# A change to a kernel

A Trainium2 kernel in Tile for eight cores. Each change is traced through the code before it is run; then its result is given, and at the end why.

## The reference

~~~python
import numpy as np
import jax
import jax.numpy as jnp
def _softmax(x, axis=-1):
    return jax.nn.softmax(x, axis=axis)
def _gelu(x):
    return jax.nn.gelu(x, approximate=True)
def _silu(x):
    return jax.nn.silu(x)
def _sigmoid(x):
    return jax.nn.sigmoid(x)
def _layernorm(x, axis=-1, eps=1e-05):
    m = jnp.mean(x, axis=axis, keepdims=True)
    v = jnp.var(x, axis=axis, keepdims=True)
    return (x - m) / jnp.sqrt(v + eps)
def _scatter_add(tgt, idx, src, axis=0):
    return tgt.at[idx].add(src)
def _segment_sum(src, seg, n):
    return jax.ops.segment_sum(src, seg, n)
kernel_name = 'mk_macaron_d1_jaxref_r8_658e68'
def setup_float32(seed: int=0):
    np.random.seed(seed)
    _w = jnp.asarray
    def _L0_attn_setup():
        import jax, jax.numpy as jnp
        import numpy as np
        D_MODEL = 128
        N_HEADS = 16
        HEAD_DIM = D_MODEL // N_HEADS
        SCALE = HEAD_DIM ** (-0.5)
        def apply_rotary(x):
            seq_len = x.shape[-2]
            freqs = 10000.0 ** (jnp.arange(0, HEAD_DIM, 2.0, dtype=jnp.float32) / HEAD_DIM)
            t = jnp.arange(seq_len, dtype=jnp.float32)
            angles = t[:, None] * freqs[None, :]
            sin = jnp.sin(angles)[None, None]
            cos = jnp.cos(angles)[None, None]
            x1, x2 = (x[..., ::2], x[..., 1::2])
            return jnp.concatenate([x1 * cos - x2 * sin, x2 * cos + x1 * sin], axis=-1)
        key = jax.random.key(0)
        ks = jax.random.split(key, 5)
        B, T = (2, 256)
        std = D_MODEL ** (-0.5)
        return {'x': jax.random.normal(ks[0], (B, T, D_MODEL), dtype=jnp.float32), 'qkv_w': jax.random.normal(ks[1], (D_MODEL, 3 * D_MODEL), dtype=jnp.float32) * std, 'qkv_b': jnp.zeros((3 * D_MODEL,), dtype=jnp.float32), 'out_w': jax.random.normal(ks[2], (D_MODEL, D_MODEL), dtype=jnp.float32) * std, 'out_b': jnp.zeros((D_MODEL,), dtype=jnp.float32)}
    _L0_attn_in = _L0_attn_setup()
    def _L0_ffn_setup():
        import jax, jax.numpy as jnp
        import numpy as np
        B, T, C = (4, 256, 128)
        E, F, K = (8, 256, 2)
        key = jax.random.key(0)
        k0, k1, k2, k3 = jax.random.split(key, 4)
        s = lambda d: 1.0 / np.sqrt(d)
        x = jax.random.normal(k0, (B, T, C), dtype=jnp.float32)
        Wr = jax.random.normal(k1, (E, C), dtype=jnp.float32) * s(C)
        W1 = jax.random.normal(k2, (E, 2 * F, C), dtype=jnp.float32) * s(C)
        W2 = jax.random.normal(k3, (E, C, F), dtype=jnp.float32) * s(F)
        return {'x': x, 'Wr': Wr, 'W1': W1, 'W2': W2}
    _L0_ffn_in = _L0_ffn_setup()
    _d = {'L0_attn_x': _L0_attn_in['x'], 'L0_attn_qkv_w': _L0_attn_in['qkv_w'], 'L0_attn_qkv_b': _L0_attn_in['qkv_b'], 'L0_attn_out_w': _L0_attn_in['out_w'], 'L0_attn_out_b': _L0_attn_in['out_b'], 'L0_ffn_Wr': _L0_ffn_in['Wr'], 'L0_ffn_W1': _L0_ffn_in['W1'], 'L0_ffn_W2': _L0_ffn_in['W2']}
    _x0 = _d['L0_attn_x']
    _d['L0_attn_x'] = jax.random.normal(jax.random.fold_in(jax.random.key(0), 1), (4, 1024, 128), dtype=_x0.dtype)
    del _x0
    return _d
def reference_float32(L0_attn_x, L0_attn_qkv_w, L0_attn_qkv_b, L0_attn_out_w, L0_attn_out_b, L0_ffn_Wr, L0_ffn_W1, L0_ffn_W2):
    def _L0_attn_ref(x, qkv_w, qkv_b, out_w, out_b):
        import jax, jax.numpy as jnp
        import numpy as np
        D_MODEL = 128
        N_HEADS = 16
        HEAD_DIM = D_MODEL // N_HEADS
        SCALE = HEAD_DIM ** (-0.5)
        def apply_rotary(x):
            seq_len = x.shape[-2]
            freqs = 10000.0 ** (jnp.arange(0, HEAD_DIM, 2.0, dtype=jnp.float32) / HEAD_DIM)
            t = jnp.arange(seq_len, dtype=jnp.float32)
            angles = t[:, None] * freqs[None, :]
            sin = jnp.sin(angles)[None, None]
            cos = jnp.cos(angles)[None, None]
            x1, x2 = (x[..., ::2], x[..., 1::2])
            return jnp.concatenate([x1 * cos - x2 * sin, x2 * cos + x1 * sin], axis=-1)
        B, T, D = x.shape
        qkv = x @ qkv_w + qkv_b
        q, k, v = jnp.split(qkv, 3, axis=-1)
        def to_heads(a):
            return a.reshape(B, T, N_HEADS, HEAD_DIM).transpose(0, 2, 1, 3)
        q, k, v = (to_heads(q), to_heads(k), to_heads(v))
        q = apply_rotary(q)
        k = apply_rotary(k)
        scores = jnp.einsum('bhqd,bhkd->bhqk', q, k) * SCALE
        weights = jax.nn.softmax(scores, axis=-1)
        attn = jnp.einsum('bhqk,bhkd->bhqd', weights, v)
        attn = attn.transpose(0, 2, 1, 3).reshape(B, T, D)
        return attn @ out_w + out_b
    def _L0_ffn_ref(x, Wr, W1, W2):
        import jax, jax.numpy as jnp
        import numpy as np
        B, T, C = (4, 256, 128)
        E, F, K = (8, 256, 2)
        Bb, Tt, Cc = x.shape
        flat = x.reshape(-1, Cc)
        N = flat.shape[0]
        logits = flat @ Wr.T
        weights, ids = jax.lax.top_k(logits, K)
        weights = jax.nn.softmax(weights, axis=-1)
        rows = jnp.arange(N)[:, None]
        router_weights = jnp.zeros((N, E), dtype=flat.dtype).at[rows, ids].add(weights)
        h = jnp.einsum('nc,efc->nef', flat, W1)
        val, gate = (h[..., :F], h[..., F:])
        act = val * jax.nn.silu(gate)
        expert_outputs = jnp.einsum('nef,ecf->nec', act, W2)
        out = jnp.einsum('nec,ne->nc', expert_outputs, router_weights)
        return out.reshape(Bb, Tt, Cc)
    x = L0_attn_x
    x = x + 0.5 * _L0_ffn_ref(_layernorm(x, axis=-1), L0_ffn_Wr, L0_ffn_W1, L0_ffn_W2)
    x = x + _L0_attn_ref(_layernorm(x, axis=-1), L0_attn_qkv_w, L0_attn_qkv_b, L0_attn_out_w, L0_attn_out_b)
    x = x + 0.5 * _L0_ffn_ref(_layernorm(x, axis=-1), L0_ffn_Wr, L0_ffn_W1, L0_ffn_W2)
    return x
_drawn_inputs = setup_float32
def setup_float32(seed=0):
    import zlib
    import numpy as np
    out = dict(_drawn_inputs(seed))
    spreads = {'L0_attn_qkv_b': (0.0, 0.1), 'L0_attn_out_b': (0.0, 0.1)}
    factors = {}
    for name, (base, spread) in spreads.items():
        noise = np.random.default_rng([zlib.crc32(name.encode()), seed]).standard_normal(out[name].shape)
        drawn = base * np.exp(spread * noise) if base else spread * noise
        out[name] = jnp.asarray(drawn.astype(out[name].dtype))
    for name, factor in factors.items():
        out[name] = (out[name] * factor).astype(out[name].dtype)
    return out
def setup_inputs():
    return {k: jnp.asarray(v).astype(jnp.bfloat16) for k, v in setup_float32(0).items()}
def reference(**inputs):
    out = reference_float32(**{k: v.astype(jnp.float32) for k, v in inputs.items()})
    return jax.tree.map(lambda v: v.astype(jnp.bfloat16), out)
~~~

## The kernel

This version passes the check below.

~~~python
from contextlib import ExitStack
import numpy as np
import ml_dtypes
import concourse.bass as bass
import concourse.tile as tile
from concourse import mybir
from concourse.libnrt import (
    TRN2_NUM_CORES_PER_NODE,
    PhysicalAddress,
    get_dma_mask_from_physical,
    logical_to_physical_core_id,
)
from concourse.kernels.custom_comms.operand import DstId, remote_transfer
AF = mybir.ActivationFunctionType
ALU = mybir.AluOpType
BF = mybir.dt.bfloat16
F32 = mybir.dt.float32
I32 = mybir.dt.int32
NODE = TRN2_NUM_CORES_PER_NODE
GROUP = [list(range(8))]
SCALE = 8.0 ** -0.5
def input_shard_spec():
    return {"L0_attn_x": (("core_a", "core_b"), "hbm", None)}
def host_consts():
    f32 = np.float32
    freqs = np.array([1.0, 10.0, 100.0, 1000.0], f32)
    t = np.arange(1024, dtype=f32)
    ang = (t[:, None] * freqs[None, :]).astype(f32).astype(np.float64)
    cos, sin = np.cos(ang), np.sin(ang)
    tab = np.zeros((2, 128, 2, 512), f32)
    for half in range(2):
        tok = half * 512 + (4 * np.arange(128)[None, :] + np.arange(4)[:, None]).reshape(-1)
        for p in range(128):
            s, i = (p % 8) // 4, p % 4
            tab[half, p, 0] = cos[tok, i]
            tab[half, p, 1] = sin[tok, i] * (-1.0 if s == 0 else 1.0)
    ident = np.eye(128).astype(ml_dtypes.bfloat16)
    mask = np.zeros((128, 16), f32)
    for p in range(128):
        mask[p, p // 8] = 1.0
    return tab, ident, mask
def phys_of(arm, rank):
    first = arm.logical - arm.logical % 8
    return logical_to_physical_core_id(first + rank, arm.node_id_4, trn_type="TRN2")
def kernel(tc, ins, outs):
    nc = tc.nc
    out = outs[0]
    x = ins["L0_attn_x"]
    qkv_w, qkv_b = ins["L0_attn_qkv_w"], ins["L0_attn_qkv_b"]
    out_w, out_b = ins["L0_attn_out_w"], ins["L0_attn_out_b"]
    wr, w1, w2 = ins["L0_ffn_Wr"], ins["L0_ffn_W1"], ins["L0_ffn_W2"]
    tab_np, ident_np, mask_np = host_consts()
    tab_d = nc.inline_tensor(tab_np, name="ropetab")
    ident_d = nc.inline_tensor(ident_np, name="ident")
    mask_d = nc.inline_tensor(mask_np, name="hmask")
    pid = nc.sync.partition_id()
    same = all(
        logical_to_physical_core_id(k, 0, trn_type="TRN2") == logical_to_physical_core_id(k, 1, trn_type="TRN2")
        for k in range(NODE)
    )
    n_arms = NODE if same else 4 * NODE
    QG = [(0, 0, 2), (1, 0, 1), (1, 1, 1)]
    with ExitStack() as st:
        cp = st.enter_context(tc.sbuf_pool(name="const", bufs=1))
        wp = st.enter_context(tc.sbuf_pool(name="work", bufs=2))
        cur = {}
        last_sil = []
        def psum_phase(wide, misc, chain=0):
            if "st" in cur:
                cur["st"].close()
            cur["st"] = ExitStack()
            cur["ps"] = cur["st"].enter_context(tc.psum_pool(name="ps", bufs=1, reuse_waits="tile"))
            cur["wide"], cur["misc"], cur["chain"] = wide, misc, chain
        def slot2(shape, dt):
            return cur["ps"].tile(shape, dt, name="s", bufs=cur["wide"])
        def slot(shape, dt):
            return cur["ps"].tile(shape, dt, name="m", bufs=cur["misc"])
        def cslot(shape, dt):
            if cur["chain"]:
                return cur["ps"].tile(shape, dt, name="c", bufs=cur["chain"])
            return slot(shape, dt)
        yp = st.enter_context(tc.psum_pool(name="yp", bufs=1, reuse_waits="tile"))
        psum_phase(0, 4, 2)
        xb = cp.tile([128, 4, 128], BF, name="xb")
        nc.sync.dma_start(out=xb[:], in_=x[0].rearrange("(p t) c -> p t c", t=4))
        ident = cp.tile([128, 128], BF, name="ident")
        nc.scalar.dma_start(out=ident[:], in_=ident_d[:, :])
        wrn = cp.tile([8, 128], BF, name="wrn")
        nc.scalar.dma_start(out=wrn[:], in_=wr[:, :])
        w1T = [cp.tile([128, 2, 2, 2, 128], BF, name=f"w1T{k}") for k in range(4)]
        w2T = [[cp.tile([128, 4, 128], BF, name=f"w2T{k}{b}") for b in range(2)] for k in range(2)]
        w1f = w1.rearrange("e f c -> (e f) c")
        w2f = w2.rearrange("e c f -> (e c) f")
        def load_w1(k):
            nc.sync.dma_start_transpose(
                out=w1T[k][:].rearrange("p e v b f -> p (e v b f)"), in_=w1f[k * 1024 : (k + 1) * 1024, :]
            )
        def load_w2(k):
            for b in range(2):
                nc.sync.dma_start_transpose(
                    out=w2T[k][b][:].rearrange("p e c -> p (e c)"), in_=w2f[k * 512 : (k + 1) * 512, b * 128 : (b + 1) * 128]
                )
        load_w1(0)
        load_w2(0)
        load_w1(1)
        load_w1(2)
        load_w2(1)
        load_w1(3)
        wqkv = cp.tile([128, 384], BF, name="wqkv")
        nc.gpsimd.dma_start(out=wqkv[:], in_=qkv_w[:, :])
        brow = cp.tile([1, 512], BF, name="brow")
        nc.gpsimd.dma_start(out=brow[:, 0:384], in_=qkv_b[None, :])
        nc.gpsimd.dma_start(out=brow[:, 384:512], in_=out_b[None, :])
        tab = cp.tile([128, 2, 512], F32, name="tab")
        nc.sync.dma_start(out=tab[:], in_=tab_d[bass.ds(pid % 2, 1), :, :, :].rearrange("o p a n -> p (o a) n"))
        hmask = cp.tile([128, 16], F32, name="hmask")
        nc.gpsimd.dma_start(out=hmask[:], in_=mask_d[:, :])
        wo = cp.tile([128, 128], BF, name="wo")
        nc.gpsimd.dma_start(out=wo[:], in_=out_w[:, :])
        def w1s(e, v, b):
            return w1T[e // 2][:, e % 2, v, b, :]
        def w2s(e, b):
            return w2T[e // 4][b][:, e % 4, :]
        epst = cp.tile([128, 1], F32, name="epst")
        nc.vector.memset(epst[:], 1e-5)
        ones = cp.tile([1, 128], BF, name="ones")
        nc.vector.memset(ones[:], 1.0)
        zeros = cp.tile([128, 512], BF, name="zeros")
        nc.vector.memset(zeros[:], 0.0)
        wrT = cp.tile([128, 8], BF, name="wrT")
        x1 = [cp.tile([128, 2, 128], F32, name=f"x1_{g}") for g in range(2)]
        x2 = [cp.tile([128, nt, 128], F32, name=f"x2_{q}") for q, (_, _, nt) in enumerate(QG)]
        res = [cp.tile([128, nt, 128], BF, name=f"res{q}") for q, (_, _, nt) in enumerate(QG)]
        gath = [cp.tile([128, 8, nt * 128], BF, name=f"gath{q}") for q, (_, _, nt) in enumerate(QG)]
        KT = [[cp.tile([128, 256], BF, name=f"KT{s}{g}") for g in range(2)] for s in range(2)]
        VA = [[cp.tile([128, 2, 16, 9], BF, name=f"VA{s}{g}") for g in range(2)] for s in range(2)]
        Qm = [cp.tile([128, 16, 256], BF, name=f"Qm{g}") for g in range(2)]
        o_n = [cp.tile([128, nt, 128], BF, name=f"o_n{q}") for q, (_, _, nt) in enumerate(QG)]
        for g in range(2):
            nc.gpsimd.memset(VA[0][g][:], 1.0)
        identq = cp.tile([128, 2, 128], BF, name="identq")
        for i in range(2):
            nc.vector.tensor_scalar(out=identq[:, i, :], in0=ident[:], scalar1=0.25 / (1 + i), scalar2=None, op0=ALU.mult)
        def warm(k, tag):
            w = (cur["ps"] if tag == "w" else yp).tile([128, 256], F32, name=tag)
            for _ in range(k):
                nc.tensor.matmul(w[:], lhsT=zeros[:, 0:128], rhs=zeros[:, 0:256], start=True, stop=True)
        def act_table(func, after):
            d = wp.tile([1, 1], F32, name="dummy")
            nc.scalar.activation(d[:], after, func)
        def rsqrt(var, nt, how):
            r = wp.tile([128, nt], F32, name="rs_r")
            if how == "act":
                nc.scalar.activation(r[:], var, AF.Sqrt, bias=epst[:], scale=1.0)
                act_table(AF.Silu, r[0:1, 0:1])
                r2 = wp.tile([128, nt], F32, name="rs_r2")
                nc.vector.reciprocal(out=r2[:], in_=r[:])
                return r2
            eng = nc.gpsimd if how == "pool" else nc.vector
            v = wp.tile([128, nt], F32, name="rs_v")
            eng.tensor_scalar(out=v[:], in0=var, scalar1=1e-5, scalar2=None, op0=ALU.add)
            eng.tensor_scalar(
                out=r[:].bitcast(I32), in0=v[:].bitcast(I32), scalar1=-0.5, scalar2=float(0x5F1FFFF9), op0=ALU.mult, op1=ALU.add
            )
            for c0, c1 in ((-0.703952253, 1.68191391), (-0.5, 1.5)):
                a = wp.tile([128, nt], F32, name="rs_a")
                r2 = wp.tile([128, nt], F32, name="rs_r2")
                eng.tensor_mul(out=a[:], in0=r[:], in1=r[:])
                if how == "pool":
                    eng.tensor_mul(out=a[:], in0=a[:], in1=v[:])
                    eng.tensor_scalar(out=a[:], in0=a[:], scalar1=c0, scalar2=c1, op0=ALU.mult, op1=ALU.add)
                    eng.tensor_mul(out=r2[:], in0=a[:], in1=r[:])
                else:
                    eng.scalar_tensor_tensor(out=a[:], in0=a[:], scalar=c0, in1=v[:], op0=ALU.mult, op1=ALU.mult)
                    eng.scalar_tensor_tensor(out=r2[:], in0=a[:], scalar=c1, in1=r[:], op0=ALU.add, op1=ALU.mult)
                r = r2
            return r
        def layernorm_T(src, nt, name, how):
            stats = wp.tile([128, nt, 6], F32, name="stats")
            mv = wp.tile([128, nt, 2], F32, name="mv")
            for t in range(nt):
                nc.vector.bn_stats(out=stats[:, t, :], in_=src(t))
            for t in range(nt):
                nc.vector.bn_aggr(out=mv[:, t, :], in_=stats[:, t, :])
            r = rsqrt(mv[:, :, 1], nt, how)
            outs_ = []
            w = min(nt, 2)
            for g in range(nt // w):
                xn = wp.tile([128, w, 128], BF, name="xn")
                pt = cslot([128, w * 128], BF)
                for i in range(w):
                    t = w * g + i
                    nc.vector.tensor_scalar(
                        out=xn[:, i, :], in0=src(t), scalar1=mv[:, t, 0:1], scalar2=r[:, t : t + 1],
                        op0=ALU.subtract, op1=ALU.mult,
                    )
                    nc.tensor.transpose(pt[:, i * 128 : (i + 1) * 128], xn[:, i, :], ident[:])
                xnT = wp.tile([128, w * 128], BF, name=f"xnT{name}", bufs=2)
                nc.vector.tensor_copy(out=xnT[:], in_=pt[:])
                outs_.append(xnT)
            return outs_
        def router(xnTs, nt):
            lg = cslot([128, nt, 8], F32)
            for t in range(nt):
                nc.tensor.matmul(
                    lg[:, t, :], lhsT=xnTs[t // 2][:, (t % 2) * 128 : (t % 2) * 128 + 128], rhs=wrT[:], start=True, stop=True
                )
            top = wp.tile([128, nt, 8], F32, name="top")
            for t in range(nt):
                nc.vector.max(out=top[:, t, :], in_=lg[:, t, :])
            ssum = wp.tile([128, nt], F32, name="ssum")
            nc.vector.tensor_add(out=ssum[:], in0=top[:, :, 0], in1=top[:, :, 1])
            th = wp.tile([128, nt, 8], F32, name="th")
            nc.vector.scalar_tensor_tensor(
                out=th[:], in0=lg[:], scalar=2.0, in1=ssum[:, :, None].to_broadcast([128, nt, 8]),
                op0=ALU.mult, op1=ALU.subtract,
            )
            nc.scalar.activation(th[:], th[:], AF.Tanh, scale=0.5)
            mask = wp.tile([128, nt, 8], F32, name="mask")
            nc.vector.tensor_tensor(out=mask[:], in0=lg[:], in1=top[:, :, 1:2].to_broadcast([128, nt, 8]), op=ALU.is_ge)
            rw = wp.tile([128, nt, 8], BF, name="rw", bufs=3)
            nc.vector.scalar_tensor_tensor(out=rw[:], in0=th[:], scalar=1.0, in1=mask[:], op0=ALU.add, op1=ALU.mult)
            return rw
        def ffn(xnT, nt, rw, resid, ytag, native, path, box, cs):
            n = nt * 128
            epk = 512 // n
            y = yp.tile([128, nt, 128], F32, name=ytag)
            if resid is not None:
                nc.tensor.matmul(y[:], lhsT=ident[:], rhs=resid, start=True, stop=False, skip_group_check=True)
            else:
                nc.tensor.matmul(
                    y[:].rearrange("p t c -> p (t c)"), lhsT=zeros[:, 0:128], rhs=zeros[:, 0:n], start=True, stop=False,
                    skip_group_check=True,
                )
            nk = 8 // epk
            xs = [wp.tile([128, epk, n], BF, name=f"xs{k}") for k in range(nk)]
            def scale_x(k):
                rwb = (cslot if cs else slot)([128, epk, n], F32)
                for i in range(epk):
                    e = epk * k + i
                    for t in range(nt):
                        nc.tensor.matmul(
                            rwb[:, i, t * 128 : (t + 1) * 128], lhsT=rw(t, e).to_broadcast([128, 128]),
                            rhs=identq[:, 0 if native(e) else 1, :], start=True, stop=True,
                        )
                xb2 = xnT[:, None, :].to_broadcast([128, epk, n])
                if path[k] == "pool":
                    rws = wp.tile([128, epk, n], BF, name="rws", bufs=4)
                    nc.scalar.copy(out=rws[:], in_=rwb[:])
                    nc.gpsimd.tensor_tensor(out=xs[k][:], in0=rws[:], in1=xb2, op=ALU.mult)
                else:
                    nc.vector.tensor_tensor(out=xs[k][:], in0=rwb[:], in1=xb2, op=ALU.mult)
            def hidden(e, bs):
                nb = len(bs)
                gv = slot([128, 2, nb, n], F32)
                for i, b in enumerate(bs):
                    nc.tensor.matmul(gv[:, 0, i, :], lhsT=w1s(e, 1, b), rhs=xnT[:], start=True, stop=True)
                for i, b in enumerate(bs):
                    nc.tensor.matmul(gv[:, 1, i, :], lhsT=w1s(e, 0, b), rhs=xs[e // epk][:, e % epk, :], start=True, stop=True)
                act = wp.tile([128, nb, n], BF, name="act", bufs=4)
                sil = wp.tile([128, nb, n], BF, name="sil", bufs=4)
                if native(e):
                    nc.scalar.activation(sil[:], gv[:, 0], AF.Silu)
                    last_sil.append(sil)
                else:
                    tg = wp.tile([128, nb, n], F32, name="tg", bufs=4)
                    nc.scalar.activation(tg[:], gv[:, 0], AF.Tanh, scale=0.5)
                    nc.vector.scalar_tensor_tensor(out=sil[:], in0=tg[:], scalar=1.0, in1=gv[:, 0], op0=ALU.add, op1=ALU.mult)
                nc.vector.tensor_mul(out=act[:], in0=gv[:, 1], in1=sil[:])
                return act
            def down(e, bs, act):
                for i, b in enumerate(bs):
                    for t in range(nt):
                        nc.tensor.matmul(
                            y[:, t, :], lhsT=act[:, i, t * 128 : (t + 1) * 128], rhs=w2s(e, b),
                            start=False, stop=(e == 7 and b == 1), skip_group_check=True,
                        )
            pre = nk if cs else 2
            for k in range(pre):
                scale_x(k)
            yield
            prev = []
            for u in range(16 // (3 - nt)):
                e, bs = (u // 2, [u % 2]) if nt == 2 else (u, [0, 1])
                prev.append((e, bs, hidden(e, bs)))
                if len(prev) > 2:
                    down(*prev.pop(0))
                yield
                if u in (1, 5) and pre < nk:
                    scale_x(pre)
                    pre += 1
                    yield
            for p in prev:
                down(*p)
            box.append(y)
            yield
        def drain(gen):
            for _ in gen:
                pass
        wab = cp.tile([128, 2, 2, 16, 2, 4], BF, name="wab")
        bab = cp.tile([128, 4], F32, name="bab")
        browp = cp.tile([1, 2, 2, 16, 2, 4], BF, name="browp")
        def prep_qkv():
            for j in range(2):
                src = wqkv[:, 128 * j : 128 * j + 128].rearrange("c (h i s) -> c h s i", i=4, s=2)
                nc.gpsimd.tensor_copy(out=wab[:, j, 0], in_=src)
                for s in range(2):
                    nc.gpsimd.tensor_copy(out=wab[:, j, 1, :, s, :], in_=src[:, :, 1 - s, :])
            for j in range(2):
                src = brow[:, 128 * j : 128 * j + 128].rearrange("c (h i s) -> c h s i", i=4, s=2)
                nc.gpsimd.tensor_copy(out=browp[:, j, 0], in_=src)
                for s in range(2):
                    nc.gpsimd.tensor_copy(out=browp[:, j, 1, :, s, :], in_=src[:, :, 1 - s, :])
            pb = cslot([128, 4], F32)
            for j in range(4):
                nc.tensor.matmul(
                    pb[:, j : j + 1], lhsT=browp[:, j // 2, j % 2].rearrange("c h s i -> c (h s i)"), rhs=ones[0:1, 0:1],
                    start=True, stop=True,
                )
            nc.vector.tensor_copy(out=bab[:], in_=pb[:])
        qrs = [cp.tile([128, 256], BF, name=f"qr{g}") for g in range(2)]
        def mask_q(grp, heads):
            for h in heads:
                nc.vector.tensor_scalar(
                    out=Qm[grp][:, h, :], in0=qrs[grp][:], scalar1=hmask[:, h : h + 1], scalar2=None, op0=ALU.mult
                )
        def spread_q(grp, heads):
            for h in heads:
                nc.sync.dma_start(out=Qm[grp][8 * h : 8 * h + 8, h, :], in_=qrs[grp][8 * h : 8 * h + 8, :])
        def qkv(grp, y):
            (layer,) = layernorm_T(lambda t: y[:, t, :], 2, "2", "pool" if grp == 0 else "dve")
            nc.scalar.copy(out=x1[grp][:], in_=y[:])
            yield
            cols = slice(grp * 256, grp * 256 + 256)
            for j in (1, 0):
                pp = cslot([128, 2, 256], F32)
                ab = []
                for k in range(2):
                    nc.tensor.matmul(
                        pp[:, k, :], lhsT=wab[:, j, k].rearrange("c h s i -> c (h s i)"), rhs=layer[:], start=True, stop=True
                    )
                for k in range(2):
                    tt = wp.tile([128, 256], F32, name=f"ab{k}")
                    nc.vector.scalar_tensor_tensor(
                        out=tt[:], in0=pp[:, k, :], scalar=bab[:, 2 * j + k : 2 * j + k + 1], in1=tab[:, k, cols],
                        op0=ALU.add, op1=ALU.mult,
                    )
                    ab.append(tt)
                if j == 1:
                    nc.vector.tensor_add(out=KT[0][grp][:], in0=ab[0][:], in1=ab[1][:])
                else:
                    qr = qrs[grp]
                    nc.vector.tensor_add(out=qr[:], in0=ab[0][:], in1=ab[1][:])
                    if grp == 0:
                        mask_q(0, range(6))
                        spread_q(0, range(6, 16))
                    else:
                        spread_q(1, range(16))
                    vps = cslot([128, 2, 128], F32)
                    for t in range(2):
                        nc.tensor.matmul(vps[:, t, :], lhsT=ones[:], rhs=brow[:, 256:384], start=True, stop=False)
                        nc.tensor.matmul(vps[:, t, :], lhsT=layer[:, t * 128 : (t + 1) * 128], rhs=wqkv[:, 256:384], start=False, stop=True)
                    nc.scalar.copy(out=VA[0][grp][:, :, :, 0:8], in_=vps[:].rearrange("p t (h d) -> p t h d", d=8))
                yield
        def exchange(grp):
            kd, vd = KT[1][grp], VA[1][grp]
            with tc.collective(replica_groups=GROUP, shared_outs=[kd[:], vd[:]], sems=1, alternate_barrier_sems=True) as cc:
                for arm in tc.SwitchCoreId([mybir.EngineType.Pool], n=n_arms):
                    r = arm.logical % 8
                    dst = phys_of(arm, r ^ 1)
                    pa = PhysicalAddress.from_phys(dst)
                    mask = get_dma_mask_from_physical(arm.pa.phys, dst)
                    to = [DstId(rid=pa.rid, pnc=pa.pnc)]
                    m1 = sum(1 << b for b in [b for b in range(16) if mask >> b & 1][0::2])
                    m2 = mask & ~m1
                    cc.remote_dma_fused([
                        remote_transfer(dst_ids=to, dma_engine_mask=m1, remote_sem=cc.sems[0].sem, src=KT[0][grp][:], dst=kd[:]),
                        remote_transfer(
                            dst_ids=to, dma_engine_mask=m2, remote_sem=cc.sems[0].sem,
                            src=VA[0][grp][:].rearrange("p t h d -> p (t h d)"), dst=vd[:].rearrange("p t h d -> p (t h d)"),
                        ),
                    ])
                    nrecv = bin(mask).count("1")
                cc.wait_inc(cc.sems[0], nrecv, acquire=[kd[:], vd[:]])
        def gather(grp):
            gt = gath[grp]
            with tc.collective(replica_groups=GROUP, shared_outs=[gt[:]], sems=1, alternate_barrier_sems=True) as cc:
                for arm in tc.SwitchCoreId([mybir.EngineType.Pool], n=n_arms):
                    r = arm.logical % 8
                    dst = phys_of(arm, 0)
                    pa = PhysicalAddress.from_phys(dst)
                    mask = get_dma_mask_from_physical(arm.pa.phys, dst)
                    bits = [b for b in range(16) if mask >> b & 1]
                    use = sum(1 << b for b in bits[:8])
                    cc.remote_dma_fused([
                        remote_transfer(
                            dst_ids=[DstId(rid=pa.rid, pnc=pa.pnc)], dma_engine_mask=use, remote_sem=cc.sems[0].sem,
                            src=res[grp][:].rearrange("p t c -> p (t c)"), dst=gt[:, r, :],
                        )
                    ])
                    if r == 0:
                        cc.wait_inc(cc.sems[0], 64, acquire=[gt[:]])
        accs = {}
        def start_acc(q):
            nt = QG[q][2]
            accs[q] = yp.tile([128, nt, 16, 9], F32, name="a")
            nc.tensor.matmul(
                accs[q][:].rearrange("p q h d -> p (q h d)"), lhsT=zeros[:, 0:128], rhs=zeros[:, 0 : nt * 144],
                start=True, stop=False, skip_group_check=True,
            )
        def attn_chunks(q, blocks):
            return [(q, kts, hp, last) for (kts, last) in blocks for hp in range(8)]
        def scores(ch):
            q, kts, hp, last = ch
            grp, t0, nt = QG[q]
            n = nt * 128
            sp = slot2([128, 2, len(kts), n], F32)
            for k, (s, kg, kt) in enumerate(kts):
                for i in range(2):
                    nc.tensor.matmul(
                        sp[:, i, k, :], lhsT=KT[s][kg][:, kt * 128 : kt * 128 + 128],
                        rhs=Qm[grp][:, 2 * hp + i, t0 * 128 : t0 * 128 + n], start=True, stop=True,
                    )
            return sp
        def expo(sp):
            p = wp.tile([128, 2, 512], BF, name="p", bufs=4)
            nc.scalar.activation(p[:], sp[:].rearrange("p i k n -> p i (k n)"), AF.Exp, scale=SCALE)
            return p
        def pv(ch, p):
            q, kts, hp, last = ch
            nt = QG[q][2]
            for i in range(2):
                h = 2 * hp + i
                for k, (s, kg, kt) in enumerate(kts):
                    for qt in range(nt):
                        c = (k * nt + qt) * 128
                        nc.tensor.matmul(
                            accs[q][:, qt, h, :], lhsT=p[:, i, c : c + 128],
                            rhs=VA[s][kg][:, kt, h, :], start=False, stop=(last and k == len(kts) - 1), skip_group_check=True,
                        )
        def normalise(q):
            a = accs[q]
            nt = QG[q][2]
            rc = wp.tile([128, nt, 16], F32, name="rc")
            nc.vector.reciprocal(out=rc[:], in_=a[:, :, :, 8])
            nc.vector.tensor_mul(
                out=o_n[q][:].rearrange("p q (h d) -> p (q h) d", d=8),
                in0=a[:].rearrange("p q h d -> p (q h) d")[:, :, 0:8],
                in1=rc[:].rearrange("p q h -> p (q h)")[:, :, None].to_broadcast([128, nt * 16, 8]),
            )
        def run_attention(chunks, bg):
            ss = {0: scores(chunks[0]), 1: scores(chunks[1])}
            if chunks[0][0] not in accs:
                start_acc(chunks[0][0])
            for i, ch in enumerate(chunks):
                p = expo(ss.pop(i))
                if i + 2 < len(chunks):
                    ss[i + 2] = scores(chunks[i + 2])
                if bg is not None:
                    next(bg, None)
                pv(ch, p)
        def out_proj(q):
            grp, t0, nt = QG[q]
            ap = cslot([128, nt, 128], F32)
            nc.tensor.matmul(
                ap[:], lhsT=ones[:], rhs=brow[:, None, 384:512].to_broadcast([1, nt, 128]), start=True, stop=False,
                skip_group_check=True,
            )
            pt = cslot([128, nt * 128], BF)
            for t in range(nt):
                nc.tensor.transpose(pt[:, t * 128 : (t + 1) * 128], o_n[q][:, t, :], ident[:])
            oT = wp.tile([128, nt * 128], BF, name="oT")
            nc.vector.tensor_copy(out=oT[:], in_=pt[:])
            for t in range(nt):
                nc.tensor.matmul(
                    ap[:, t, :], lhsT=oT[:, t * 128 : (t + 1) * 128], rhs=wo[:], start=False, stop=True, skip_group_check=True
                )
            nc.vector.tensor_add(out=x2[q][:], in0=ap[:], in1=x1[grp][:, t0 : t0 + nt, :])
        def back(q, ytag, native, box=None):
            nt = QG[q][2]
            out_proj(q)
            yield
            (xnT,) = layernorm_T(lambda t: x2[q][:, t, :], nt, "3", "dve")
            yield
            rw = router([xnT], nt)
            yield
            box = []
            yield from ffn(xnT, nt, lambda t, e: rw[:, t, e : e + 1], None, ytag, lambda e: native, ["dve"] * 4, box, False)
            nc.vector.tensor_add(out=res[q][:], in0=box[0][:], in1=x2[q][:])
            yield
        for g in range(2):
            nc.gpsimd.memset(Qm[g][:].bitcast(F32), 0.0)
        xn1 = layernorm_T(lambda t: xb[:, t, :], 4, "1", "act")
        pt = cslot([128, 8], BF)
        nc.tensor.transpose(pt[:], wrn[:], ident[0:8, 0:8])
        nc.vector.tensor_copy(out=wrT[:], in_=pt[:])
        rw1 = router(xn1, 4)
        boxes = [[], []]
        drain(ffn(
            xn1[0], 2, lambda t, e: rw1[:, t, e : e + 1], xb[:, 0:2, :], "a", lambda e: True, ["dve", "dve", "pool", "pool"],
            boxes[0], False,
        ))
        warm(60, "y")
        def front1():
            yield from ffn(
                xn1[1], 2, lambda t, e: rw1[:, 2 + t, e : e + 1], xb[:, 2:4, :], "y", lambda e: e < 4, ["pool"] * 4, boxes[1], True
            )
            yield from qkv(1, boxes[1][0])
            exchange(1)
            yield
        bg = front1()
        next(bg)
        prep_qkv()
        drain(qkv(0, boxes[0][0]))
        exchange(0)
        for _ in range(8):
            next(bg)
        act_table(AF.Exp, last_sil[-1][0:1, 0, 0:1])
        def kts(*blocks):
            return [(s, kg, kt) for s, kg in blocks for kt in range(2)]
        psum_phase(2, 2)
        run_attention(attn_chunks(0, [(kts((0, 0)), False), (kts((1, 0)), False)]), bg)
        drain(bg)
        run_attention(attn_chunks(0, [(kts((0, 1)), False), (kts((1, 1)), True)]), None)
        normalise(0)
        def backs():
            yield from back(0, "y", False)
            gather(0)
            yield
            yield from back(1, "y", False)
            gather(1)
            yield
        every = [(kts((0, 0), (0, 1)), False), (kts((1, 0), (1, 1)), True)]
        bg = backs()
        run_attention(attn_chunks(1, every), bg)
        normalise(1)
        run_attention(attn_chunks(2, every), bg)
        normalise(2)
        psum_phase(0, 3, 2)
        tail = back(2, "a", True)
        for _ in range(3):
            next(tail)
            next(bg, None)
        drain(bg)
        drain(tail)
        gather(2)
        warm(40, "w")
        cur["st"].close()
        ov = out.rearrange("b (h p t) c -> p (b h) (t c)", h=2, t=4)
        with tc.If(pid == 0):
            for q, (grp, t0, nt) in enumerate(QG):
                c = (2 * grp + t0) * 128
                nc.sync.dma_start(out=ov[:, :, c : c + nt * 128], in_=gath[q][:])
~~~

## The check

Each version is built for the chip and then run in the instruction-level simulator with its race detector on. The run must end, and the outputs must be finite and agree with the reference within bounds. A version can fail by a data race, a semaphore race, a deadlock, NaN or inf, wrong values, a read of memory that it has not written, or a refusal by the build. The simulator fills memory that was never written with NaN and refuses most reads of bytes that still belong to an earlier tile. Tile gives a tile its slot at its first write; tiles of one tag take their slots in the order in which the code first writes them, while other ready work may be reordered; a deadlock over slots is found when the kernel is built.

## Change 1, to the kernel above

~~~diff
--- before.py
+++ after.py
@@ -63,7 +63,7 @@
     with ExitStack() as st:
         cp = st.enter_context(tc.sbuf_pool(name="const", bufs=1))
         wp = st.enter_context(tc.sbuf_pool(name="work", bufs=2))
-        cur = {}
+        cur = {"alt": False, "flip": False}
         last_sil = []
         def psum_phase(wide, misc, chain=0):
             if "st" in cur:
@@ -74,8 +74,14 @@
         def slot2(shape, dt):
             return cur["ps"].tile(shape, dt, name="s", bufs=cur["wide"])
         def slot(shape, dt):
+            if cur["alt"]:
+                cur["flip"] = not cur["flip"]
+                if cur["flip"]:
+                    return slot2(shape, dt)
             return cur["ps"].tile(shape, dt, name="m", bufs=cur["misc"])
         def cslot(shape, dt):
+            if cur["alt"]:
+                return slot2(shape, dt)
             if cur["chain"]:
                 return cur["ps"].tile(shape, dt, name="c", bufs=cur["chain"])
             return slot(shape, dt)
@@ -311,6 +317,7 @@
                 nc.gpsimd.tensor_copy(out=browp[:, j, 0], in_=src)
                 for s in range(2):
                     nc.gpsimd.tensor_copy(out=browp[:, j, 1, :, s, :], in_=src[:, :, 1 - s, :])
+        def prep_bias():
             pb = cslot([128, 4], F32)
             for j in range(4):
                 nc.tensor.matmul(
@@ -438,7 +445,9 @@
                             accs[q][:, qt, h, :], lhsT=p[:, i, c : c + 128],
                             rhs=VA[s][kg][:, kt, h, :], start=False, stop=(last and k == len(kts) - 1), skip_group_check=True,
                         )
+        normed = set()
         def normalise(q):
+            normed.add(q)
             a = accs[q]
             nt = QG[q][2]
             rc = wp.tile([128, nt, 16], F32, name="rc")
@@ -448,7 +457,7 @@
                 in0=a[:].rearrange("p q h d -> p (q h) d")[:, :, 0:8],
                 in1=rc[:].rearrange("p q h -> p (q h)")[:, :, None].to_broadcast([128, nt * 16, 8]),
             )
-        def run_attention(chunks, bg):
+        def run_attention(chunks, bg, steps):
             ss = {0: scores(chunks[0]), 1: scores(chunks[1])}
             if chunks[0][0] not in accs:
                 start_acc(chunks[0][0])
@@ -456,7 +465,7 @@
                 p = expo(ss.pop(i))
                 if i + 2 < len(chunks):
                     ss[i + 2] = scores(chunks[i + 2])
-                if bg is not None:
+                for _ in range(steps):
                     next(bg, None)
                 pv(ch, p)
         def out_proj(q):
@@ -480,7 +489,7 @@
             nt = QG[q][2]
             out_proj(q)
             yield
-            (xnT,) = layernorm_T(lambda t: x2[q][:, t, :], nt, "3", "dve")
+            (xnT,) = layernorm_T(lambda t: x2[q][:, t, :], nt, "3", "act" if native else "dve")
             yield
             rw = router([xnT], nt)
             yield
@@ -488,8 +497,8 @@
             yield from ffn(xnT, nt, lambda t, e: rw[:, t, e : e + 1], None, ytag, lambda e: native, ["dve"] * 4, box, False)
             nc.vector.tensor_add(out=res[q][:], in0=box[0][:], in1=x2[q][:])
             yield
-        for g in range(2):
-            nc.gpsimd.memset(Qm[g][:].bitcast(F32), 0.0)
+        prep_qkv()
+        nc.gpsimd.memset(Qm[0][:].bitcast(F32), 0.0)
         xn1 = layernorm_T(lambda t: xb[:, t, :], 4, "1", "act")
         pt = cslot([128, 8], BF)
         nc.tensor.transpose(pt[:], wrn[:], ident[0:8, 0:8])
@@ -510,7 +519,8 @@
             yield
         bg = front1()
         next(bg)
-        prep_qkv()
+        nc.gpsimd.memset(Qm[1][:].bitcast(F32), 0.0)
+        prep_bias()
         drain(qkv(0, boxes[0][0]))
         exchange(0)
         for _ in range(8):
@@ -519,32 +529,30 @@
         def kts(*blocks):
             return [(s, kg, kt) for s, kg in blocks for kt in range(2)]
         psum_phase(2, 2)
-        run_attention(attn_chunks(0, [(kts((0, 0)), False), (kts((1, 0)), False)]), bg)
+        run_attention(attn_chunks(0, [(kts((0, 0)), False), (kts((1, 0)), False)]), bg, 2)
         drain(bg)
-        run_attention(attn_chunks(0, [(kts((0, 1)), False), (kts((1, 1)), True)]), None)
+        run_attention(attn_chunks(0, [(kts((0, 1)), False), (kts((1, 1)), True)]), None, 0)
         normalise(0)
         def backs():
             yield from back(0, "y", False)
             gather(0)
             yield
+            while 1 not in normed:
+                yield
             yield from back(1, "y", False)
             gather(1)
             yield
         every = [(kts((0, 0), (0, 1)), False), (kts((1, 0), (1, 1)), True)]
         bg = backs()
-        run_attention(attn_chunks(1, every), bg)
+        run_attention(attn_chunks(1, every), bg, 2)
         normalise(1)
-        run_attention(attn_chunks(2, every), bg)
+        run_attention(attn_chunks(2, every), bg, 2)
         normalise(2)
-        psum_phase(0, 3, 2)
-        tail = back(2, "a", True)
-        for _ in range(3):
-            next(tail)
-            next(bg, None)
         drain(bg)
-        drain(tail)
+        cur["alt"] = True
+        drain(back(2, "a", True))
         gather(2)
-        warm(40, "w")
+        warm(64, "y")
         cur["st"].close()
         ov = out.rearrange("b (h p t) c -> p (b h) (t c)", h=2, t=4)
         with tc.If(pid == 0):
~~~

### Trace

1. The diff, hunk by hunk.
 - `cur` gains `"alt"` and `"flip"`. `slot` and `cslot` can now return `slot2` (tag "s") instead of tags "m" and "c".
 - `prep_qkv` is split. The bias part (`pb`, `bab`) becomes `prep_bias`.
 - `normed` records which `q` has been normalised.
 - `run_attention` takes `steps` and advances `bg` that many times per chunk.
 - `back` uses rsqrt "act" when `native`, so only for q=2.
 - `prep_qkv()` moves ahead of the first layernorm. The `Qm[1]` memset moves to after the first `next(bg)`.
 - `backs` idles until 1 is in `normed`.
 - `psum_phase(0, 3, 2)` is removed. The tail runs with `alt` true, and the final warm uses tag "y" of `yp`.

2. PSUM space. In `psum_phase(2, 2)`, tag "s" is `[128, 2, len(kts), n]` F32. For q=0 that is 2·2·256·4 = 4096 B, and for q=1 and q=2 it is 2·4·128·4 = 4096 B, so each slot is two banks and two slots take four. "m" takes two, "y" one and "a" one, which totals 8. The removed phase needed 3 + 2 plus one for "w", plus the two of `yp`. The new tail adds no tag: "s" and "m" exist already, and `warm(64, "y")` uses `yp.tile([128, 256])`, 1 KiB in a slot of one bank. The space fits exactly.

3. Does a smaller tile in an "s" slot cross a bank? `ap` is 512 B, `pt` is 256 B, `lg` is 32 B, `rwb` at n=128, epk=4 is 2048 B, and `gv` `[128, 2, 2, 128]` F32 is 2048 B. All lie in the first bank of the slot, and every matmul output is at most 512 B wide. The Trainium skill's PSUM page says a starting matmul clears bits for the whole bank. In `ap` the one accumulating group starts once with `start=True` over all its columns, then the projection adds. `pt` is a separate slot with separate banks, so nothing clears the bits of `ap`. In `gv` and `rwb` every group is single-shot. This closes.

4. Slot order in the tail, by hand. `flip` starts False and changes only under `alt`.
 - `out_proj(2)`: `ap` takes s0 once the exponential of the second-last chunk has read its scores. `pt` takes s1 after the last chunk's. `pt` frees at the copy to `oT`, which needs only `o_n[2]`. `ap` frees at the add into `x2[2]`.
 - layernorm `pt` needs one of those two; by then `x2[2]` is an input, so both are freed without it.
 - `lg` takes the other. It frees after the `mask` op, which waits on nothing later.
 - `scale_x(0)`: `flip` becomes True, tag "s". `scale_x(1)`: False, tag "m". Both are read by `tensor_tensor` into `xs`.
 - `hidden` units 0 to 7 alternate s, m, s, m. Each `gv` frees after its SiLU and multiply. `act` has 4 buffers and at most 3 are in `prev`, so unit 3 finds one free and the oldest `down` has been traced.
 No tile waits for a slot whose release depends on that tile. The tail's `y` uses tag "a", freed when `normalise(2)` has read `accs[2]`. No cycle.

5. Is any `bg` code still live when `alt` turns on, so that tags mix? Count the yields. `back(0)`, nt=2: 3 before the ffn, 1 after two `scale_x`, 16 units plus 2 extra yields at u=1 and u=5, 1 for the box, 1 for `res`, total 24; the gather makes 25. `run_attention` for q=1 has 16 chunks at two steps, 32 calls, so the last 7 yield in `while 1 not in normed`. `normalise(1)` then adds 1. For q=2, 32 more calls cover `back(1)`: 3 + 1 + 8 + 1 + 1 = 14, then `gather(1)`. The generator ends in that run, and `drain(bg)` precedes `cur["alt"] = True`. Were the idle loop missing, `out_proj(1)` would be traced ahead of the write of `o_n[1]`; the loop prevents it. It cannot spin at `drain(bg)`, since 1 is already in the set.

6. `front1` at two steps. One call, then 8, reach unit 7 (e=3, the last native one). What remains is 8 units, box, three qkv yields and the exchange: 13 calls, done in chunk 6 of 16 instead of chunk 12. So is anything for q=0's second half read too early? Its blocks (0,1) and (1,1) are read only in the second `run_attention`, after `drain(bg)`. `steps` 0 with `bg` None makes no `next` call. Two units per chunk still share the two "m" slots, and their readers are independent of `pv` for that chunk, so scores and exponentials go on.

7. Moved `prep_qkv`. Its sources `wqkv` and `brow[:, 0:384]` are loaded by DMAs traced much earlier; `wab` and `browp` are allocated just before the function. `prep_bias` reads `browp` and `ones`, both written before. `bab` is written before `qkv(0)` reads it. On GpSimd the copies are SBUF to SBUF, legal. The GPSIMD page warns of consecutive Pool instructions reading other cores' partitions; these copies read DMA data and keep partitions, and the one-partition `browp` stays on partition 0.

8. `Qm[1]` memset. Is it written before its zeros matter? The writes are `spread_q(1, range(16))` inside `qkv(1)`, reached only after nine more calls of `bg`, so the memset is traced first and the DMA depends on it. The reads come in q=1 scores. `Qm[0]` is still cleared before `mask_q(0, ...)`. Closes.

9. rsqrt "act" for q=2. `var` is `mv[:, :, 1]`, `[128, 1]`; `epst` is set at the start; `r[0:1, 0:1]` feeds the dummy SiLU. The result `rs_r2` is F32 with nt=1 columns and `layernorm_T` reads `r[:, 0:1]`. The ACT pages give Sqrt a loose error budget but a small measured error, and layer 1 takes the same function. A later Tanh in `router` costs at most a table load. Values hold.

10. Collectives. The order stays exchange 0, exchange 1, gather 0, 1, 2, the same on all cores, so barrier alternation has the same parity. `gather(0)` now falls at about chunk 12 of q=1, after `res[0]` is written, and `gather(1)` falls inside the q=2 run after `res[1]`. Receive counts (64 for 8 senders with 8 engines each) are untouched. DMA transposes belong only to the weight loads. How the barrier semaphores are held is not printed, and the diff leaves it alone.

11. Final warm. `w` of tag "y" follows the `y` of `back(1)`, read by the `res[1]` add. It reads only `zeros` and nothing reads it. `cur["st"].close()` follows with all uses traced.

12. Weighing. No fault survives. The riskiest new access is the tail's use of "s" for `ap`, `pt`, `lg`, the `rwb` of `scale_x(0)` and half of the `gv` tiles; it closes on `return slot2(shape, dt)` with two slots and at most two needed at once. The next riskiest is `out_proj(1)`, closed by `while 1 not in normed`. The forecast is a pass, with some residual doubt over the earlier collectives.

Verdict before the run: it passes the check (chance of passing: 88 in 100).

### Result

The version passed the check.

## Why change 1 passed

A near version produced NaN or inf:

~~~text
concourse.bass_interp.WorkerFailure: Worker process crashed during simulation: 1 (exit code 1), 2 (exit code 1), 3 (exit code 1), 4 (exit code 1), 5 (exit code 1), 6 (exit code 1), 7 (exit code 1), 8 (exit code 1)
Worker 1 raised bass_rust.NonfiniteError: m_3454 has 16384 nan elements, 100%
(The other workers' errors are in this exception's `raised`, and on stderr.)
~~~

From that version to this one:

~~~diff
--- before.py
+++ after.py
@@ -446,5 +446,7 @@
                             rhs=VA[s][kg][:, kt, h, :], start=False, stop=(last and k == len(kts) - 1), skip_group_check=True,
                         )
+        normed = set()
         def normalise(q):
+            normed.add(q)
             a = accs[q]
             nt = QG[q][2]
@@ -536,4 +538,6 @@
             gather(0)
             yield
+            while 1 not in normed:
+                yield
             yield from back(1, "y", False)
             gather(1)
~~~

The pass rests on trace order. Tile makes `nc.tensor.transpose(pt[:, t * 128 : (t + 1) * 128], o_n[q][:, t, :], ident[:])` wait for `normalise(1)` only if that write is traced first.

`back(0)` has 24 yields and `gather(0)` adds a 25th. Two steps over 16 chunks make 32 calls, so call 26, still inside the q=1 run, would trace `out_proj(1)`. But `normalise(1)`, the only writer of `o_n[1]`, follows that run. `while 1 not in normed:` makes calls 26 to 32 idle, and `normed.add(q)` releases the generator. The q=2 run then finishes `back(1)` (14 yields) and `gather(1)`.

The near version lacks exactly these lines. Its transpose reads `o_n[1]` before any write, and the check fills such memory with NaN. The message's 16384 elements, 100%, equal 128 × 128, one tag "m" tile: likely `pt`, which with `chain` 0 comes from `slot`.

In the kernel before the change, one step per chunk gave only 16 calls in the q=1 run, so `back(1)` began after `normalise(1)`. The rule comes from the code and the check; the message confirms the NaN.

On a chip. No chip run of this version is shown, and a pass in the simulator leaves that open.

The trace in hindsight. The forecast was right. Step 5 decided it: it counted 25 yields against 32 calls, and said that without the loop `out_proj(1)` "would be traced ahead of the write of `o_n[1]`", which the near version's run bears out.

Step 8 is false in "reached only after nine more calls of `bg`". After the memset come 16 unit calls, one for the box, one for the layernorm and one for `j == 1`; `spread_q(1, range(16))` is traced in the twentieth call. Its conclusion, memset first, stands.

Step 10 left open how the barrier semaphores are held, which is not printed; the pass settles that doubt for the simulator only.

To carry over. When a background generator is advanced more often per chunk, count its yields against the calls and check that each tile it reads is written earlier in trace order, since a read traced before its only writer gets no dependency on it.
